# A change to a kernel

A Trainium2 kernel in raw Bass. Each change is traced through the code before it is run; then its result is given, and at the end why.

## The inputs

The reference program's inputs, by name, type and shape:

~~~text
L0_attn_hidden_states: float32 [1, 1024, 512]
L0_attn_up_w: float32 [128, 512]
L0_attn_gate_w: float32 [128, 512]
L0_attn_local_point: float32 [128]
L0_attn_local_approx_output: float32 [512, 128]
L0_attn_fuse_weight: float32 [512, 128, 6]
L0_attn_discount_factor: float32 [6]
L0_attn_ffn_gate_w: float32 [1248, 512]
L0_attn_ffn_up_w: float32 [1248, 512]
L0_attn_ffn_down_w: float32 [512, 1248]
L0_ffn_router_w: float32 [8, 512]
L0_ffn_router_b: float32 [8]
L0_ffn_A: float32 [8, 16, 512]
L0_ffn_Bm: float32 [8, 512, 16]
L1_attn_Wq: float32 [512, 512]
L1_attn_bq: float32 [512]
L1_attn_Wk: float32 [512, 512]
L1_attn_bk: float32 [512]
L1_attn_Wv: float32 [512, 512]
L1_attn_bv: float32 [512]
L1_attn_Wo: float32 [512, 512]
L1_attn_bo: float32 [512]
L1_ffn_base_W: float32 [512, 512]
L1_ffn_base_b: float32 [512]
L1_ffn_router_W: float32 [15, 512]
L1_ffn_router_b: float32 [15]
L1_ffn_A: float32 [8, 16, 512]
L1_ffn_B: float32 [8, 512, 16]
L1_ffn_expert_map: int32 [15]
~~~

## The kernel

This version passes the check below. Parts that the changes do not touch are left out, as marked.

~~~python
from contextlib import ExitStack
import numpy as np
import concourse.bass as bass
from concourse import mybir
F32 = mybir.dt.float32
F32R = mybir.dt.float32r
BF16 = mybir.dt.bfloat16
I32 = mybir.dt.int32
ALU = mybir.AluOpType
ACT = mybir.ActivationFunctionType
AX = mybir.AxisListType
P = 128
TOK, D = 1024, 512
KD = D // P
NT = TOK // P
HALF = TOK // 2
# ... lines 17 to 29 left out
HEADS, HD = 32, 16
GH = 4
GROUPS = HEADS // GH
QK_ROWS = 3 * HD
SIDE = 64
ST_ROWS = QK_ROWS + 2
STACKS = 3
HEAD_ORDER = (0, 2, 1, 3)
DEN_COLS = GH * HALF // P
EPS = 1e-5
MASKED = -1.0e30
# ... lines 41 to 45 left out
RES_AT = {name: n for n, name in enumerate(RESIDENT)}
def weight_items():
    items, arrays = [], []
    def add(dest, name):
# ... lines 50 to 52 left out
    for half in range(2):
        add("ring", "gate_up")
        for c in range(FC):
            add("ring", f"ffn{c}")
            if half == 0:
                add("resident", f"res{c}")
    for m in range(KD):
        add("ring", f"qk{m}")
    add("ring", "lora1")
    for n in range(2):
        add(f"v{n}", f"wv{n}")
    for n in range(2):
        add(f"base{n}", f"base{n}")
    for n in range(2):
        add(f"wo{n}", f"wo{n}")
    return items, arrays
ITEMS, ARRAYS = weight_items()
def lay_out_weights(w):
# ... lines 71 to 77 left out
    at = {name: n for n, name in enumerate(ARRAYS)}
# ... lines 79 to 105 left out
    for n, name in enumerate(RESIDENT):
# ... lines 107 to 113 left out
    for name, a in (("wv", w["L1_attn_Wv"]), ("base", w["L1_ffn_base_W"]), ("wo", w["L1_attn_Wo"])):
        t = kxm(a)
        for n in range(2):
            put(f"{name}{n}", 0, t[:, 2 * n:2 * n + 2])
    router1 = np.zeros((P, KD, ROUTES_PAD), np.float32)
    router1[:, :, :ROUTES] = kxm(w["L1_ffn_router_W"])
    return out, router1
VEC_POINT, VEC_ROUTER0, VEC_ROUTER1, VEC_Q, VEC_K, VEC_V = 0, 1, 2, 3, 3 + KD, 3 + 2 * KD
VECS = VEC_V + KD
QSTEPS = [(0, j) for j in range(HT)] + [(1, j) for j in range(NT)]
STEPS = len(QSTEPS)
# ... lines 125 to 137 stand in the diff
DIVIDE_AT[GROUPS - 1, STEPS - 2] = (KD - 1, 0)
OUT_AT = {0: (GROUPS - 1, 2), 1: (GROUPS - 1, 5)}
OUT_PARTS = 2 * (KD - 1)
X_AFTER = (3, 4)
def step_width(s):
    half, j = QSTEPS[s]
    return HALF - max(0, P * j - HALF * half)
def per_bank(s):
    return 2 if step_width(s) <= 2 * P else 1
def score_bank(s, place):
    hh = HEAD_ORDER[place]
    return (place, 0) if per_bank(s) == 1 else (hh // 2, hh % 2)
def banks_before(g, s):
    per_group = [GH // per_bank(n) for n in range(STEPS)]
# ... lines 152 to 178 stand in the diff
        if g == g0 and 0 <= part < OUT_PARTS:
            todo.append(("o", k, part))
    return todo
def psum_users():
    users = [("x", 0), ("x", 1)]
    for half in range(2):
        users += [("s", half), ("f", half * FC), ("l", half)]
        for c in range(1, FC):
            users.append(("f", half * FC + c))
            if c in X_AFTER:
# ... lines 189 to 199 stand in the diff
def build(nc, stream, router1, x_in, vec, bias_rows, discount, expert_map, heads_dram, max_dram, u_dram, den_dram, out):
    nodes = ExitStack()
    with nodes:
        def sem(name):
            return nodes.enter_context(nc.semaphore(name))
# ... lines 205 to 211 stand in the diff
        stage = sb(nodes, "stage", [P, 2, SLOT])
        ring_hi = sb(nodes, "ring_hi", [P, 2, SLOT], F32R)
        ring_lo = sb(nodes, "ring_lo", [P, 2, SLOT], F32R)
        stats = sb(nodes, "stats", [P, NT, 6])
        mean_var = sb(nodes, "mean_var", [P, NT, 2])
        rstd = sb(nodes, "rstd", [P, NT])
        eps_col = sb(nodes, "eps_col", [P, 1])
        vec_sb = sb(nodes, "vec_sb", [P, VECS])
        disc = sb(nodes, "disc", [P, ORDERS])
        ratio = sb(nodes, "ratio", [P, ORDERS])
        logit = sb(nodes, "logit", [P, NT, ROUTES_PAD])
        prob = sb(nodes, "prob", [P, NT, ROUTES_PAD])
        rest = sb(nodes, "rest", [P, NT, ROUTES_PAD])
        chosen = sb(nodes, "chosen", [P, NT, ROUTES_PAD])
        top = sb(nodes, "top", [P, NT, 8])
        rowmax = sb(nodes, "rowmax", [P, NT])
        norm = sb(nodes, "norm", [P, NT])
        gate = sb(nodes, "gate", [P, NT, NE])
        map_i = sb(nodes, "map_i", [P, ROUTES], I32)
        map_f = sb(nodes, "map_f", [P, ROUTES])
        expert_id = sb(nodes, "expert_id", [P, NE])
        onehot = sb(nodes, "onehot", [P, NE, ROUTES])
        rw_stage = sb(nodes, "rw_stage", [P, KD * ROUTES_PAD])
        rw_hi = sb(nodes, "rw_hi", [P, KD, ROUTES_PAD], F32R)
        rw_lo = sb(nodes, "rw_lo", [P, KD, ROUTES_PAD], F32R)
# ... lines 237 to 256 left out
        nodes.enter_context(block1)
        qst = sb(block1, "qst", [P, STACKS, 2, TOK], F32R)
        kst = sb(block1, "kst", [P, STACKS, 2, TOK], F32R)
# ... lines 260 to 266 left out
        maxcol = sb(block1, "maxcol", [P, 2, GH, NT])
        maxrest = sb(block1, "maxrest", [P, 2, GH, NT // 2])
        negm = sb(block1, "negm", [GH * NT, 2, 2, P], F32R)
# ... lines 270 to 277 left out
        slot = [nodes.enter_context(nc.psum_tensor(f"slot{n}", [P, 2, 512], F32)) for n in range(2)]
        bank = [nodes.enter_context(nc.psum_tensor(f"bank{n}", [P, 512], F32)) for n in range(4)]
        S = {name: sem(name) for name in (
            "ident_ready const_ready x_landed0 x_landed1 x_landed2 x_landed3 vec_landed "
# ... lines 282 to 288 left out
            "v_done v_free y_done y_free "
            "max_ready max_free max_joined m_ready m_hi m_free "
# ... lines 291 to 295 left out
        def queries(g):
            return qst[:, g % STACKS]
        def keys(g):
            return kst[:, g % STACKS]
        def head_rows(hh, rows):
            side = hh // 2
            return slice(SIDE * side, SIDE * side + rows)
        def slot_of(user):
            return slot[USERS[USER_AT[user]][1][0] // 2]
        def bank_of(user):
            n = USERS[USER_AT[user]][1][0]
            return slot[n // 2][:, n % 2, :]
        def freed(user):
            n = USER_AT[user]
            waits = []
            for b in USERS[n][1]:
                before = [u for u, at in USERS[:n] if b in at]
                if before:
                    kind, k = before[-1]
                    waits.append((S["t_lo"], 7 * k + 1) if kind == "s" else (S[f"{kind}_free"], k + 1))
# ... lines 316 to 319 left out
        def x_bank(q, n):
            return slot_of(("x", q))[:, n, :] if q < 6 else bank[2 * (q - 6) + n][:, :]
        def o_bank(t):
            return slot_of(("o", t // 2))[:, t % 2, :] if t < 4 else bank[t - 4][:, :]
        def wait_slot(pe, user):
            for f in freed(user):
                pe.wait_ge(*f)
        item_at, ring_at = {}, {}
        for n, (dest, name) in enumerate(ITEMS):
            item_at[(name, sum(1 for d, m in ITEMS[:n] if m == name))] = n
# ... lines 330 to 365 left out
        block = nodes.enter_context(nc.Block())
        @block.sync
        def _(sp):
# ... lines 369 to 380 left out
            def stack(g):
                m, z = g // 2, g % 3
                if g >= 3:
                    sp.wait_ge(S["st_ready"], banks_before(g - 2, 0))
                if g < STACKS:
                    sp.wait_ge(S["blank"], g + 1)
                for n, which in enumerate("qk"):
                    sp.wait_ge(S[f"{which}_stored"], 32 * (m + 1))
                    for side in range(2):
                        first = heads_dram[m, n, GH * (g % 2) + 2 * side]
                        st = queries(g) if which == "q" else keys(g)
                        for row, rows in ((0, 2 * HD), (2 * HD, HD)) if which == "q" else ((0, HD), (HD, 2 * HD)):
                            at = SIDE * side + row
                            sp.dma_start(st[at:at + rows].bitcast(F32),
                                         bass.AP(first.tensor, first.offset,
                                                 [[TOK, rows], [2 * HD * TOK, 2], [1, TOK]])
                                         ).then_inc(S[f"stacks{z}"], 16)
            def store(which, m):
                sp.wait_ge(S[f"{which}_free"], m + 1)
                for part in range(2):
                    first = heads_dram[m, "qk".index(which), 0, part * HD]
                    sp.dma_start(bass.AP(first.tensor, first.offset, [[2 * HD * TOK, 2 * GH], [TOK, HD], [1, TOK]]),
                                 nat[which, part].bitcast(F32)).then_inc(S[f"{which}_stored"], 16)
            def neg_max(g):
                sp.wait_ge(S["m_free"], g + 1)
                first = max_dram[g, 0]
                sp.dma_start(bass.AP(first.tensor, first.offset, [[P, GH * NT], [GH * TOK, 2], [1, P]]),
                             negm[:, g % 2].bitcast(F32)).then_inc(S["negm_stored"], 16)
                sp.wait_ge(S["negm_stored"], 16 * (g + 1))
                for side in range(2):
                    first = max_dram[g, 0, 2 * side]
                    at = SIDE * side + QK_ROWS
                    sp.dma_start(queries(g)[at:at + 2].bitcast(F32),
                                 bass.AP(first.tensor, first.offset, [[GH * TOK, 2], [1, 2 * TOK]])
                                 ).then_inc(S[f"negm_landed{g % 2}"], 16)
            def gather(g, half):
# ... lines 417 to 424 left out
                to = (slice(GH * HD * (g % 2), GH * HD * (g % 2 + 1)), slice(half * HALF, (half + 1) * HALF))
                sp.dma_start(u_all[to], bass.AP(u_dram.tensor, u_dram[e, 0].offset, [[32 * HALF, GH], [1, HD * HALF]])
                             ).then_inc(S[f"u_landed{half}"], 16)
                sp.dma_start(den[:, half, :],
                             bass.AP(u_dram.tensor, u_dram[e, HD].offset,
                                     [[32 * HALF, GH], [DEN_COLS, P // GH], [1, DEN_COLS]])
                             ).then_inc(S[f"den_landed{half}"], 16)
            def spread_den(g, half):
# ... lines 433 to 437 left out
                to = (slice(GH * HD * (g % 2), GH * HD * (g % 2 + 1)), slice(half * HALF, (half + 1) * HALF))
                sp.dma_start(den_all[to], bass.AP(den_dram.tensor, den_dram[e, 0].offset,
                                                  [[HALF, GH], [0, HD], [1, HALF]])
                             ).then_inc(S[f"u_landed{half}"], 16)
            for m, name in enumerate(("lora1", "wv0", "wv1", "base0")):
                store("q", m)
                store("k", m)
                weights(item_at[(name, 0)])
# ... lines 446 to 457 stand in the diff
                    if s == LAG + 3 and g > 0:
                        spread_den(g - 1, 1)
                    if s == HT + LAG:
# ... lines 461 to 467 stand in the diff
                sp.dma_start(out[t], x_sb[:, t, :]).then_inc(S["stored"], 16)
            gather(GROUPS - 1, 1)
            spread_den(GROUPS - 1, 1)
            for t in range(NT):
                store_out(t)
            sp.wait_ge(S["stored"], 16 * NT)
        @block.gpsimd
        def _(pool):
            pool.memset(ident[:], 0.0).then_inc(S["ident_ready"], 1)
            pool.wait_ge(S["ident_ready"], 1)
            pool.affine_select(out=ident[:], in_=ident[:], compare_op=ALU.not_equal, fill=1.0, base=0,
# ... lines 479 to 493 stand in the diff
            for n, row in enumerate((base_bc, bo_bc)):
                pool.dma_start(row, bias_rows[n].partition_broadcast(P)).then_inc(S["bias_landed"], 16)
            pool.memset(v_sb[:, :, :, HD:].rearrange("p t h d -> p (t h d)"), 1.0).then_inc(S["k_ones"], 1)
            pool.wait_ge(S["xn_ready"], 2 * NT)
            for g in range(STACKS):
                pool.memset(keys(g).rearrange("p b n -> p (b n)").bitcast(F32), 1.0).then_inc(S["blank"], 1)
            pool.wait_ge(S["bias_landed"], 32)
            pool.tensor_tensor(bo_bc, bo_bc, base_bc, ALU.add).then_inc(S["k_ones"], 1)
            pool.wait_ge(S["k_ones"], 2)
            for t in range(NT):
                pool.tensor_tensor(x_sb[:, t, :], x_sb[:, t, :], bo_bc, ALU.add).then_inc(S["y_biased"], 1)
            for t in range(NT):
                pool.wait_ge(S["y_free"], t + 1)
                pool.wait_ge(S["y_biased"], t + 1)
                pool.tensor_tensor(x_sb[:, t, :], x_sb[:, t, :], y_sb[t % 2], ALU.add).then_inc(S["y_added"], 1)
            for g in range(GROUPS):
                for s, (half, j) in enumerate(QSTEPS):
                    if s in DIAGONAL:
                        b = GH * (STEPS * g + s) % NPROB
                        pool.wait_ge(S["exp_done"], banks_before(g, s + 1))
                        part = probs[:, b:b + GH, 0:P]
                        pool.affine_select(out=part, in_=part, compare_op=ALU.is_ge, fill=0.0, base=0,
                                           pattern=[[0, GH], [1, P]], channel_multiplier=-1
                                           ).then_inc(S["masked"], 1)
        @block.scalar
        def _(act):
            def split_hi(n):
# ... lines 521 to 531 left out
                act.activation(destination(n)[0], stage[:, n % 2, :], ACT.Copy).then_inc(S["w_hi"], 1)
            def std(q):
                act.wait_ge(S["stat_ready"], q + 1)
                t = 2 * (q % 4)
                if q == 0:
                    act.wait_ge(S["const_ready"], 1)
                act.activation(rstd[:, t:t + 2], mean_var[:, t:t + 2, 1], ACT.Sqrt, bias=eps_col[:, 0:1]
                               ).then_inc(S["std_ready"], 1)
            def turned_hi(q):
                t = 2 * (q % 4) * P
                act.wait_ge(S["x_turned"], q + 1)
                if q < 6:
                    act.activation(xt_hi[:, :, t:t + 2 * P].rearrange("p k (t n) -> p t k n", t=2),
                                   slot_of(("x", q))[:].rearrange("p t (k n) -> p t k n", k=KD), ACT.Copy
                                   ).then_inc(S["xt_hi_ready"], 1)
                else:
                    for n in range(2):
                        last = act.activation(xt_hi[:, :, t + n * P:t + (n + 1) * P],
                                              x_bank(q, n).rearrange("p (k n) -> p k n", k=KD), ACT.Copy)
                    last.then_inc(S["xt_hi_ready"], 1)
            def term(half, o):
# ... lines 553 to 559 left out
                src = slot_of(("s", half))[:, 1, :] if o == 0 else term_f[:, o % 2, :]
                act.activation(term_hi[:, k % 3, :], src, ACT.Copy).then_inc(S["t_hi"], 1)
# ... lines 562 to 570 left out
            for half in range(2):
                term(half, 0)
                for c in range(FC):
# ... lines 574 to 583 left out
                    if c == 1:
                        act.wait_ge(S["hw_f_ready"], half + 1)
                        act.activation(hw_hi[:], lora_h[:], ACT.Copy).then_inc(S["hw_hi_ready"], 1)
# ... lines 587 to 589 left out
                    act.activation(silu[0:m, :], slot_of(("f", k))[0:m, 0, :], ACT.Silu).then_inc(S["silu_ready"], 1)
# ... lines 591 to 593 left out
                    act.activation(h_hi[0:m, c % 2, :], h_f[0:m, :], ACT.Copy).then_inc(S["h_hi_ready"], 1)
                    if c == 0:
                        act.wait_ge(S["l_a_ready"], half + 1)
                        act.activation(lora_h[:], slot_of(("l", half))[:, 0, :], ACT.Copy
                                       ).then_inc(S["lora_h_ready"], 1)
                        act.wait_ge(S["const_ready"], 2)
# ... lines 600 to 616 left out
            turned_hi(7)
            def project_hi(which, m):
                bias = vec_sb[:, VEC_Q + m:VEC_Q + m + 1] if which == "q" else vec_sb[:, VEC_K + m:VEC_K + m + 1]
                act.wait_ge(S[f"{which}_ready"], m + 1)
                if m >= 1:
                    act.wait_ge(S[f"{which}_stored"], 32 * m)
                act.activation(nat[which, 0], slot_of((which, m))[:].rearrange("p a n -> p (a n)"), ACT.Identity,
                               bias=bias).then_inc(S[f"{which}_hi"], 1)
            def neg_max_hi(g):
# ... lines 626 to 632 stand in the diff
                act.wait_ge(S["pv_done"], STEPS * g + HT + NT * half)
                if g >= 1:
                    act.wait_ge(S[f"u_stored{half}"], 16 * g)
                act.activation(u_sb[:, e % 2, :], bank[3][:], ACT.Copy).then_inc(S["u_free"], 1)
            def attn_split_hi(m, half):
                k = 2 * m + half
                act.wait_ge(S["attn_f"], k + 1)
                if k == 0:
                    act.wait_ge(S["y_done"], NT)
                at = slice(half * HALF, (half + 1) * HALF)
# ... lines 643 to 648 left out
            for m, names in enumerate((["qk2"], ["qk3"], ["lora1", "wv0"]), 1):
# ... lines 650 to 655 left out
            act.activation(lora_h1, slot_of(("a", 0))[:].rearrange("p a n -> p (a n)"), ACT.Copy
# ... lines 657 to 659 left out
            act.activation(hw1[0], hw_f1, ACT.Copy).then_inc(S["hw_hi_ready"], 1)
            act.wait_ge(S["k_ones"], 1)
            for t in range(NT):
                act.wait_ge(S["v_done"], t + 1)
                act.activation(v_sb[:, t, :, 0:HD], bank[t % 4][:].rearrange("p (h d) -> p h d", d=HD), ACT.Copy
                               ).then_inc(S["v_free"], 1)
                if t in (1, 3):
                    split_hi(item_at[(f"base{t // 2}", 0)])
            neg_max_hi(0)
            for t in range(NT):
                act.wait_ge(S["y_done"], t + 1)
# ... lines 671 to 676 stand in the diff
                        take_u(g, 0)
                    if s == LAG and g > 0:
                        take_u(g - 1, 1)
                    n, heads = step_width(s), per_bank(s)
                    if STEPS * g + s > LAG:
                        act.wait_ge(S["pv_done"], STEPS * g + s - LAG)
                    elif s == LAG:
                        act.wait_ge(S["y_added"], NT)
                    for place in range(GH // heads):
                        b = banks_before(g, s) + place
                        hh = HEAD_ORDER[place] if heads == 1 else heads * place
                        to = (GH * (STEPS * g + s) + hh) % NPROB
                        act.wait_ge(S["st_ready"], b + 1)
# ... lines 690 to 696 stand in the diff
                    if (g, s) in SPLIT_AT:
                        split_hi(item_at[(SPLIT_AT[g, s], 0)])
            take_u(GROUPS - 1, 1)
            attn_split_hi(KD - 1, 1)
        @block.tensor
        def _(pe):
            def product(out_ap, a, b, start, stop):
                pe.matmul(out_ap, a[0], b[0], start=start, stop=False)
                pe.matmul(out_ap, a[0], b[1], start=False, stop=False)
# ... lines 706 to 731 left out
            for half in range(2):
# ... lines 733 to 735 left out
                ps = slot_of(("s", half))
                wait_slot(pe, ("s", half))
                from_xt(ps[:, 0, :], w, 0, P, tok0, HALF)
                from_xt(ps[:, 1, :], w, P, 2 * P, tok0, HALF).then_inc(S["s_ready"], 1)
# ... lines 740 to 759 left out
                for c in range(FC):
# ... lines 761 to 763 left out
                    ps = slot_of(("f", k))
                    mg, mu = (FSHORT + NE, FSHORT) if c == 0 else (P, P)
                    from_xt(ps[0:mg, 0, :], w, 0, mg, tok0, HALF)
                    from_xt(ps[0:mu, 1, :], w, P, P + mu, tok0, HALF).then_inc(S["f_ready"], 1)
                    if c == 0:
                        wait_slot(pe, ("l", half))
                        pe.wait_ge(S["w_lo"], res_item("lora_a") + 1)
                        ps = slot_of(("l", half))
                        w = tuple(t.rearrange("p (k m) -> p k m", k=KD) for t in res("lora_a"))
                        from_xt(ps[:, 0, :], w, 0, P, tok0, HALF)
                        pe.wait_ge(S["lgt_ready"], half + 1)
                        for t in range(HT):
                            last = pe.transpose(ps[:, 1, t * NE:(t + 1) * NE],
# ... lines 777 to 779 left out
                    if c == 1:
                        pe.wait_ge(S["gate_ready"], half + 1)
                        ps = slot_of(("l", half))
                        for t in range(HT):
                            last = pe.transpose(ps[:, 1, t * P:(t + 1) * P],
# ... lines 785 to 798 left out
            def project(which, m, halves=range(2)):
# ... lines 800 to 803 left out
                for n in halves:
                    last = from_xt(slot_of((which, m))[:, n, :], w, at, at + P, n * HALF, HALF)
                if 1 in halves:
                    last.then_inc(S[f"{which}_ready"], 1)
            def route_logits(n):
                return from_xt(slot_of(("r", 0))[0:ROUTES_PAD, n, :], (rw_hi, rw_lo), 0, ROUTES_PAD, n * HALF, HALF)
# ... lines 810 to 826 left out
                project("q", m)
                project("k", m)
            pe.wait_ge(S["w_lo"], item_at[("lora1", 0)] + 1)
            wait_slot(pe, ("a", 0))
            n1, hi1, lo1 = ring_of("lora1")
            a1 = tuple(t[:, 0:D].rearrange("p (k m) -> p k m", k=KD) for t in (hi1, lo1))
            b1 = (hi1[:, D:], lo1[:, D:])
            for n in range(2):
                last = from_xt(slot_of(("a", 0))[:, n, :], a1, 0, P, n * HALF, HALF)
# ... lines 836 to 852 stand in the diff
                    pe.wait_ge(S["v_free"], t - 3)
# ... lines 854 to 864 stand in the diff
                if t >= 4:
                    pe.wait_ge(S["y_free"], t - 3)
# ... lines 867 to 877 stand in the diff
            wait_slot(pe, ("w", 0))
            for t in range(NT):
                last = pe.transpose(slot_of(("w", 0))[:, t // 4, t % 4 * P:(t % 4 + 1) * P],
                                    gate_x1[:, t].rearrange("p e r -> p (e r)"), ident[:])
            last.then_inc(S["w_ready"], 1)
            pe.wait_ge(S["w_lo"], item_at[("wv1", 0)] + 1)
            for t in range(NT):
                values(t)
            pe.wait_ge(S["w_lo"], item_at[("base1", 0)] + 1)
# ... lines 887 to 892 stand in the diff
                of, at = score_bank(s, place)
                b = banks_before(g, s) + of
                n = step_width(s)
                q0 = HALF * (half + 1) - n
                if at == 0 and b >= 3:
                    pe.wait_ge(S["exp_done"], b - 2)
                if b == 0:
                    pe.wait_ge(S["v_free"], NT)
                    pe.wait_ge(S["y_free"], NT)
                if s == 0 and place == 0:
                    pe.wait_ge(S[f"negm_landed{g % 2}"], 32 * (g // 2 + 1))
                rows = head_rows(hh, ST_ROWS)
                last = pe.matmul(bank[b % 3][:, at * n:(at + 1) * n], keys(g)[rows, hh % 2, j * P:(j + 1) * P],
                                 queries(g)[rows, hh % 2, q0:q0 + n], start=True, stop=True)
                if at == per_bank(s) - 1:
                    last.then_inc(S["st_ready"], 1)
            def weigh_values(k):
                g, s = k // STEPS, k % STEPS
# ... lines 911 to 917 left out
                stop = s in (HT - 1, STEPS - 1)
                for hh in range(GH):
                    last = pe.matmul(bank[3][32 * hh:32 * hh + HD + 1, c0:HALF], v_sb[:, j, GH * g + hh, :],
                                     probs[:, (GH * k + hh) % NPROB, 0:HALF - c0], start=(j == 0), stop=stop)
# ... lines 922 to 926 left out
            for g in range(GROUPS):
                for s in range(STEPS):
                    for hh in range(GH):
                        score(g, s, hh)
                        for kind, u, part in extras(g, s, hh):
                            if kind == "max":
                                maxima(u)
                            elif kind == "m":
                                turn_maxima(u)
                            elif kind == "o":
                                if part == 0:
# ... lines 938 to 940 left out
                                out_project(2 * u + part // (KD - 1), part % (KD - 1))
                        k = STEPS * g + s - LAG
                        if hh == GH - 1 and k >= 0:
                            weigh_values(k)
            for k in range(STEPS * GROUPS - LAG, STEPS * GROUPS):
                weigh_values(k)
            pe.wait_ge(S["exp_done"], banks_before(GROUPS, 0))
            pe.wait_ge(S["u_free"], 2 * GROUPS)
# ... lines 949 to 958 left out
        def _(dve):
# ... lines 960 to 992 left out
            def turned_lo(q):
                t = 2 * (q % 4) * P
                dve.wait_ge(S["xt_hi_ready"], q + 1)
                for n in range(2):
                    at = (slice(None), slice(None), slice(t + n * P, t + (n + 1) * P))
# ... lines 998 to 1002 left out
            def route(n_tok, routes, e):
                src = slot_of(("l", e))[:, 1, 0:HT * NE] if e < 2 else bank[0][:, 0:NT * ROUTES_PAD]
                w = NE if e < 2 else ROUTES_PAD
                src = src.rearrange("p (t e) -> p t e", e=w)[:, :, 0:routes]
                then(dve.tensor_reduce(rowmax[:, 0:n_tok], src, AX.X, ALU.max))
# ... lines 1008 to 1023 left out
                then(dve.tensor_reduce(norm[:, 0:n_tok], over[:, 0:n_tok, 0:routes], AX.X, ALU.add))
# ... lines 1025 to 1046 left out
            dve.wait_ge(S["const_ready"], 3)
# ... lines 1048 to 1060 left out
            def lora_weighted(half):
                dve.wait_ge(S["l_b_ready"], half + 1)
                dve.wait_ge(S["lora_h_ready"], half + 1)
                dve.tensor_tensor(lora_h[:], slot_of(("l", half))[:, 1, :], lora_h[:], ALU.mult
# ... lines 1065 to 1067 left out
            def take_out(t):
                dve.wait_ge(S["out_ready"], t + 1)
                dve.tensor_tensor(x_sb[:, t, :], bank[t % HT][:, :], x_sb[:, t, :], ALU.add
# ... lines 1071 to 1075 left out
            for half in range(2):
                ps = slot_of(("s", half))
                dve.wait_ge(S["s_ready"], half + 1)
                then(dve.tensor_scalar(delta[:], ps[:, 0, :], vec_sb[:, VEC_POINT:VEC_POINT + 1], None, ALU.subtract))
# ... lines 1080 to 1083 left out
                dve.scalar_tensor_tensor(term_f[:, 1, :], delta[:], ratio[:, 0:1], ps[:, 1, :], ALU.mult, ALU.mult
                                         ).then_inc(S["t_f"], 1)
                dve.tensor_tensor(term_lo[:, k % 3, :], ps[:, 1, :], term_hi[:, k % 3, :].bitcast(F32), ALU.subtract
# ... lines 1087 to 1090 left out
                for c in range(FC):
# ... lines 1092 to 1101 left out
                    ps = slot_of(("f", k))
                    if c == 1:
                        lora_weighted(half)
                    if c == 0:
                        dve.wait_ge(S["f_ready"], k + 1)
                        dve.tensor_scalar(lgt[FSHORT:FSHORT + NE, :], ps[FSHORT:FSHORT + NE, 0, :],
                                          vec_sb[FSHORT:FSHORT + NE, VEC_ROUTER0:VEC_ROUTER0 + 1], None, ALU.add
# ... lines 1109 to 1113 left out
                    dve.tensor_tensor(h_f[0:m, :], ps[0:m, 1, :], silu[0:m, :], ALU.mult).then_inc(S["h_f_ready"], 1)
# ... lines 1115 to 1137 left out
                            split_lo(item_at[("ffn0", 1)])
                        else:
                            split_lo(item_at[("qk1", 0)])
            for q in (6, 7):
                for t in range(2 * q - 8, 2 * q - 6):
                    take_out(t)
                statistics(q)
            for q in (6, 7):
                invert_std(q)
# ... lines 1147 to 1153 stand in the diff
            def project_lo(which, m):
                col = (VEC_Q if which == "q" else VEC_K) + m
                dve.wait_ge(S[f"{which}_hi"], m + 1)
                dve.scalar_tensor_tensor(nat[which, 1], slot_of((which, m))[:].rearrange("p a n -> p (a n)"),
                                         vec_sb[:, col:col + 1], nat[which, 0].bitcast(F32), ALU.add, ALU.subtract
                                         ).then_inc(S[f"{which}_free"], 1)
            dve.wait_ge(S["r_ready"], 1)
            dve.tensor_scalar(lgt1, slot_of(("r", 0))[0:ROUTES_PAD].rearrange("p a n -> p (a n)"),
                              vec_sb[0:ROUTES_PAD, VEC_ROUTER1:VEC_ROUTER1 + 1], None, ALU.add
# ... lines 1163 to 1171 left out
            then(dve.tensor_reduce(gate[:].rearrange("p t e -> p (t e)"),
                                   hw_f1[:, 0:NT * NE * ROUTES].rearrange("p (e n) -> p e n", n=ROUTES), AX.X, ALU.add))
            spread(gate_x1, gate, NT)
            project_lo("k", 0)
            for m, names in enumerate((["qk2"], ["qk3"], ["lora1", "wv0"]), 1):
                for name in names:
                    split_lo(item_at[(name, 0)])
                project_lo("q", m)
                project_lo("k", m)
            split_lo(item_at[("wv1", 0)])
            dve.wait_ge(S["w_ready"], 1)
            dve.wait_ge(S["a_free"], 1)
            dve.tensor_tensor(hw_f1, slot_of(("w", 0))[:].rearrange("p a n -> p (a n)"), lora_h1, ALU.mult
                              ).then_inc(S["w_free"], 1)
            dve.wait_ge(S["hw_hi_ready"], 3)
            dve.tensor_tensor(hw1[1], hw_f1, hw1[0].bitcast(F32), ALU.subtract
# ... lines 1188 to 1209 stand in the diff
                dve.wait_ge(S[f"den_landed{half}"], 16 * (g + 1))
                dve.reciprocal(den[:, half, :], den[:, half, :]).then_inc(S["den_inverted"], 1)
            def divide(m, half):
                k = 2 * m + half
                at = slice(half * HALF, (half + 1) * HALF)
                dve.wait_ge(S[f"u_landed{half}"], 32 * (2 * m + 2))
                dve.tensor_tensor(u_all[:, at], u_all[:, at], den_all[:, at], ALU.mult).then_inc(S["attn_f"], 1)
            def attn_split_lo(m, half):
                k = 2 * m + half
                at = slice(half * HALF, (half + 1) * HALF)
                dve.wait_ge(S["attn_hi_ready"], k + 1)
                dve.scalar_tensor_tensor(attn_lo[:, m, at], u_all[:, at], vec_sb[:, VEC_V + m:VEC_V + m + 1],
                                         attn_hi[:, m, at].bitcast(F32), ALU.add, ALU.subtract
                                         ).then_inc(S["attn_lo_ready"], 1)
            for t in range(NT):
                for u in range(UNITS * t // NT, UNITS * (t + 1) // NT):
                    row_max(u)
# ... lines 1227 to 1237 stand in the diff
                            if kind == "max":
                                row_max(u)
                    if s == LAG + 2 and g > 0:
                        invert_den(g - 1, 1)
                    if s == HT + LAG + 2:
                        invert_den(g, 0)
                    if (g, s) in DIVIDE_AT:
                        divide(*DIVIDE_AT[g, s])
                    if (g, s - 2) in DIVIDE_AT:
# ... lines 1247 to 1250 left out
            invert_den(GROUPS - 1, 1)
            def take_out_project(t):
                dve.wait_ge(S["o_ready"], t + 1)
                dve.tensor_tensor(x_sb[:, t, :], o_bank(t), x_sb[:, t, :], ALU.add).then_inc(S["out_sb_ready"], 1)
# ... lines 1255 to 1261 left out
def kernel(**inputs):
# ... lines 1263 to 1273 left out
    arrays = {
        "stream": stream, "router1": router1.reshape(P, -1),
        "x": np.ascontiguousarray(w["L0_attn_hidden_states"].reshape(NT, P, D)), "vec": vec,
        "bias_rows": np.stack([w["L1_ffn_base_b"], w["L1_attn_bo"]]),
# ... lines 1278 to 1280 left out
    args = [nc.dram_tensor(f"in_{n}", a.shape, mybir.dt.from_np(a.dtype), kind="ExternalInput").ap()
            for n, a in arrays.items()]
    y = nc.dram_tensor("out_y", (NT, P, D), F32, kind="ExternalOutput").ap()
    heads_dram = nc.dram_tensor("heads_dram", (KD, 2, 2 * GH, 2 * HD, TOK), F32).ap()
    max_dram = nc.dram_tensor("max_dram", (GROUPS, 2, GH, TOK), F32).ap()
    u_dram = nc.dram_tensor("u_dram", (2 * GROUPS, P, HALF), F32).ap()
    den_dram = nc.dram_tensor("den_dram", (2 * GROUPS, GH, HALF), F32).ap()
# ... lines 1288 to 1290 left out
~~~

## The check

Each version is built for the chip and then run in the instruction-level simulator with its race detector on. The run must end, and the outputs must be finite and agree with the reference within bounds. A version can fail by a data race, a semaphore race, a deadlock, NaN or inf, wrong values, a read of memory that it has not written, or a refusal by the build. The simulator fills memory that was never written with NaN and refuses most reads of bytes that still belong to an earlier tile. The race detector takes semaphore waits and drains, with what follows from them, as order. Queue order serves between TensorE's matmuls and transposes, except in the row-tile case below; on another engine it does not order a compute instruction's write after an earlier compute instruction's read, whatever the distance. It also counts as data races, when nothing orders them, two engines on one PSUM bank and 32-partition quadrant, reads included; two matmuls from different row tiles of one tiling mode into one bank and quadrant; and two Pool instructions in which different Q7 cores both read or both write the same 16 partitions, the cores being counted from each operand's start partition. A wait on an engine's compute instruction covers its earlier compute instructions. Most reads of SBUF or PSUM bytes last written under another tensor's name are refused, padding included.

## Change 1, to the kernel above

~~~diff
--- before.py
+++ after.py
@@ -125,13 +125,18 @@
 DIAGONAL = [s for s, (half, j) in enumerate(QSTEPS) if j >= HT * half]
 LAG = 2
 NPROB = GH * (LAG + 1)
-MAX_UNITS = [(i, hh, c, min(512, (i + 1) * P - c)) for i in range(NT) for c in range(0, (i + 1) * P, 512)
-             for hh in HEAD_ORDER]
+def max_units():
+    units = []
+    for i in range(NT):
+        for c in range(0, (i + 1) * P, 512):
+            n = min(512, (i + 1) * P - c)
+            units += [(i, (0, 1), c, n)] if n <= 2 * P else [(i, (0,), c, n), (i, (1,), c, n)]
+    return units
+MAX_UNITS = max_units()
 UNITS = len(MAX_UNITS)
-UNIT_COST = 64
-MAX_START = 6
-MAX_END = 5
-EARLY_UNITS = KD * NT
+UNIT_COST = 128
+MAX_START = 4
+MAX_END = 3
 VECTOR_COLUMNS = 400
 SPLIT_AT = {(0, 0): "wo0", (0, 1): "wo1"}
 DIVIDE_AT = {(g, s): (g // 2 - 1, half) for g in range(2, GROUPS, 2) for half, s in ((0, 1), (1, 9))}
@@ -152,27 +157,28 @@
     return g * sum(per_group) + sum(per_group[:s])
 def max_plan():
     plan = {}
-    for g in range(1, GROUPS):
-        first = 0 if g == 1 else STEPS * (g - 2) + MAX_START + (g == 2)
+    for g in range(2, GROUPS):
+        first = 0 if g == 2 else STEPS * (g - 2) + MAX_START
         places = [(p // STEPS, p % STEPS, hh) for p in range(first, STEPS * (g - 1) + MAX_END + 1)
-                  for hh in range(GH)]
+                  for hh in (1, 3)]
         room = [GH * step_width(s) - 2 * VECTOR_COLUMNS * ((q, s) in DIVIDE_AT or (q, s) in SPLIT_AT)
                 for q, s, _ in places]
-        n = EARLY_UNITS if g == 1 else 0
-        work = sum(MAX_UNITS[u][3] + UNIT_COST for u in range(n, UNITS))
+        n = 0
+        cost = [2 * len(slots) * w + UNIT_COST for _, slots, _, w in MAX_UNITS]
+        work = sum(cost)
         done = passed = 0
         for place, r in zip(places, room):
             passed += r
             while n < UNITS and done * sum(room) < passed * work:
                 plan.setdefault(place, []).append(("max", g * UNITS + n, 0))
-                done += MAX_UNITS[n][3] + UNIT_COST
+                done += cost[n]
                 n += 1
         assert n == UNITS
     return plan
 MAX_PLAN = max_plan()
 def extras(g, s, hh):
     todo = list(MAX_PLAN.get((g, s, hh), []))
-    if g + 1 < GROUPS and (s, hh) == (MAX_END + 1, GH - 1):
+    if 1 <= g < GROUPS - 1 and (s, hh) == (MAX_END + 1, GH - 1):
         todo.append(("m", g + 1, 0))
     for k, (g0, s0) in OUT_AT.items():
         part = GH * (s - s0) + hh
@@ -189,11 +195,11 @@
                 users.append(("x", 2 + 2 * half + X_AFTER.index(c)))
     users += [("r", 0)] + [(which, m) for m in range(KD) for which in ("q", "k")]
     users += [("a", 0), ("w", 0)]
+    for g in range(2):
+        users += [("max", UNITS * g + u) for u in range(UNITS)] + [("m", g)]
+    users += [(kind, k) for g in range(GROUPS) for s in range(STEPS) for hh in range(GH)
+              for kind, k, _ in extras(g, s, hh) if kind != "o"]
     users = [(user, (2 * (n % 2), 2 * (n % 2) + 1)) for n, user in enumerate(users)]
-    single = [("max", u) for u in range(UNITS)] + [("m", 0)] + [("max", UNITS + u) for u in range(EARLY_UNITS)]
-    single += [(kind, k) for g in range(GROUPS) for s in range(STEPS) for hh in range(GH)
-               for kind, k, _ in extras(g, s, hh) if kind != "o"]
-    users += [(user, (n % 4,)) for n, user in enumerate(single)]
     return users + [(("o", n), (2 * n, 2 * n + 1)) for n in range(2)]
 USERS = psum_users()
 USER_AT = {u: n for n, (u, _) in enumerate(USERS)}
@@ -205,7 +211,8 @@
         def sb(stack, name, shape, dt=F32):
             return stack.enter_context(nc.sbuf_tensor(name, shape, dt))
         ident = sb(nodes, "ident", [P, P])
-        causal = sb(nodes, "causal", [P, NT * P], BF16)
+        late_row = sb(nodes, "late_row", [P, 2, P], BF16)
+        late_key = sb(nodes, "late_key", [P, 2, P], BF16)
         x_sb = sb(nodes, "x_sb", [P, NT, D])
         xt_hi = sb(nodes, "xt_hi", [P, KD, TOK], F32R)
         xt_lo = sb(nodes, "xt_lo", [P, KD, TOK], F32R)
@@ -446,12 +453,14 @@
                 if m in (1, 2):
                     stack(m - 1)
             weights(item_at[("base1", 0)])
+            stack(2)
             neg_max(0)
+            neg_max(1)
             for name in ("wo0", "wo1"):
                 weights(item_at[(name, 0)])
             for g in range(GROUPS):
                 for s in range(STEPS):
-                    if s == 0 and g + 2 < GROUPS:
+                    if s == 0 and g >= 1 and g + 2 < GROUPS:
                         stack(g + 2)
                     if s == LAG and g > 0:
                         gather(g - 1, 1)
@@ -461,7 +470,7 @@
                         gather(g, 0)
                     if s == HT + LAG + 3:
                         spread_den(g, 0)
-                    if s == MAX_END + 2 and g + 1 < GROUPS:
+                    if s == MAX_END + 2 and 1 <= g < GROUPS - 1:
                         neg_max(g + 1)
             def store_out(t):
                 sp.wait_ge(S["out_sb_ready"], t + 1)
@@ -479,15 +488,23 @@
                                pattern=[[-1, P]], channel_multiplier=1).then_inc(S["ident_ready"], 1)
             pool.memset(eps_col[:], EPS).then_inc(S["const_ready"], 1)
             pool.memset(prob[:], -1.0).then_inc(S["const_ready"], 1)
-            pool.memset(causal[:], 0.0).then_inc(S["const_ready"], 1)
+            for part in range(2):
+                rows = slice(SIDE * part, SIDE * part + SIDE)
+                pool.memset(late_row[rows].rearrange("p a n -> p (a n)"), 0.0).then_inc(S["const_ready"], 1)
+                pool.memset(late_key[rows].rearrange("p a n -> p (a n)"), 0.0).then_inc(S["const_ready"], 1)
             pool.dma_start(vec_sb[:], vec).then_inc(S["vec_landed"], 16)
             pool.dma_start(disc[:], discount.partition_broadcast(P)).then_inc(S["vec_landed"], 16)
             pool.dma_start(map_i[:], expert_map.partition_broadcast(P)).then_inc(S["vec_landed"], 16)
             pool.dma_start(rw_stage[:], router1).then_inc(S["vec_landed"], 16)
-            pool.wait_ge(S["const_ready"], 3)
-            pool.affine_select(out=causal[:, (NT - 1) * P:], in_=causal[:, (NT - 1) * P:], compare_op=ALU.is_ge,
-                               fill=MASKED, base=0, pattern=[[-1, P]], channel_multiplier=1
-                               ).then_inc(S["const_ready"], 1)
+            pool.wait_ge(S["const_ready"], 6)
+            for part in range(2):
+                rows = slice(SIDE * part, SIDE * part + SIDE)
+                pool.affine_select(out=late_row[rows], in_=late_row[rows], compare_op=ALU.not_equal, fill=1.0,
+                                   base=0, pattern=[[SIDE, 2], [-1, P]], channel_multiplier=1
+                                   ).then_inc(S["const_ready"], 1)
+                pool.affine_select(out=late_key[rows], in_=late_key[rows], compare_op=ALU.is_ge, fill=MASKED,
+                                   base=0, pattern=[[SIDE, 2], [-1, P]], channel_multiplier=1
+                                   ).then_inc(S["const_ready"], 1)
             pool.iota(expert_id[:], pattern=[[1, NE]], base=0, channel_multiplier=0,
                       allow_small_or_imprecise_dtypes=True).then_inc(S["const_ready"], 1)
             pool.wait_ge(S["out_free"], 8)
@@ -626,7 +643,7 @@
                 act.wait_ge(S["m_ready"], g + 1)
                 if g >= 2:
                     act.wait_ge(S["negm_stored"], 16 * (g - 1))
-                act.activation(negm[:, g % 2, 0, :], bank_of(("m", g))[0:GH * NT, 0:P], ACT.Copy, scale=-1.0
+                act.activation(negm[:, g % 2, 0, :], slot_of(("m", g))[0:GH * NT, 0, 0:P], ACT.Copy, scale=-1.0
                                ).then_inc(S["m_hi"], 1)
             def take_u(g, half):
                 e = 2 * g + half
@@ -671,6 +688,7 @@
                 if t >= 2:
                     act.wait_ge(S["y_added"], t - 1)
                 act.activation(y_sb[t % 2], bank[t % 4][:, :], ACT.Copy).then_inc(S["y_free"], 1)
+            neg_max_hi(1)
             for g in range(GROUPS):
                 for s, (half, j) in enumerate(QSTEPS):
                     if s == HT + LAG:
@@ -690,7 +708,7 @@
                         act.activation(probs[:, to:to + heads, 0:n],
                                        bank[b % 3][:, 0:heads * n].rearrange("p (h n) -> p h n", n=n),
                                        ACT.Exp, scale=HD ** -0.5).then_inc(S["exp_done"], 1)
-                    if s == MAX_END + 1 and g + 1 < GROUPS:
+                    if s == MAX_END + 1 and 1 <= g < GROUPS - 1:
                         neg_max_hi(g + 1)
                     if (g, s - 1) in DIVIDE_AT:
                         attn_split_hi(*DIVIDE_AT[g, s - 1])
@@ -836,17 +854,33 @@
             last.then_inc(S["a_ready"], 1)
             def maxima(u):
                 g = u // UNITS
-                i, hh, c, n = MAX_UNITS[u % UNITS]
+                i, slots, c, n = MAX_UNITS[u % UNITS]
                 wait_slot(pe, ("max", u))
                 if u % UNITS == 0:
-                    pe.wait_ge(S[f"stacks{g % 3}"], 128 * (g // 3 + 1))
-                rows = head_rows(hh, QK_ROWS)
-                pe.matmul(bank_of(("max", u))[:, 0:n], queries(g)[rows, hh % 2, i * P:(i + 1) * P],
-                          keys(g)[rows, hh % 2, c:c + n], start=True, stop=True).then_inc(S["max_ready"], 1)
+                    pe.wait_ge(S[f"stacks{g % STACKS}"], 128 * (g // STACKS + 1))
+                    if g == 0:
+                        pe.wait_ge(S["const_ready"], 10)
+                diagonal = c + n == (i + 1) * P
+                ps = slot_of(("max", u))
+                for k, sl in enumerate(slots):
+                    for side in range(2):
+                        rows = slice(SIDE * side, SIDE * side + QK_ROWS)
+                        last = pe.matmul(ps[:, side, k * n:(k + 1) * n], queries(g)[rows, sl, i * P:(i + 1) * P],
+                                         keys(g)[rows, sl, c:c + n], start=(k == 0),
+                                         stop=(k == len(slots) - 1 and not diagonal), skip_group_check=True)
+                if diagonal:
+                    for part in range(2):
+                        for side in range(2):
+                            rows = slice(SIDE * side, SIDE * side + SIDE)
+                            for k in range(len(slots)):
+                                last = pe.matmul(ps[:, side, (k + 1) * n - P:(k + 1) * n], late_row[rows, part, :],
+                                                 late_key[rows, part, :], start=False,
+                                                 stop=(part == 1 and k == len(slots) - 1), skip_group_check=True)
+                last.then_inc(S["max_ready"], 1)
             def turn_maxima(g):
                 pe.wait_ge(S["max_joined"], g + 1)
                 wait_slot(pe, ("m", g))
-                pe.transpose(bank_of(("m", g))[0:GH * NT, 0:P],
+                pe.transpose(slot_of(("m", g))[0:GH * NT, 0, 0:P],
                              maxcol[:, g % 2].rearrange("p h i -> p (h i)"), ident[:]).then_inc(S["m_ready"], 1)
             def values(t):
                 if t >= 4:
@@ -854,11 +888,9 @@
                 for k in range(KD):
                     last = product(bank[t % 4][:, :], tuple(x[:, k, t * P:(t + 1) * P] for x in xt),
                                    tuple(x[:, k, :] for x in v_w), k == 0, k == KD - 1)
-                    if k == KD - 1:
-                        last.then_inc(S["v_done"], 1)
-                    p = GH * t + k
-                    for u in range(UNITS * p // (KD * NT), UNITS * (p + 1) // (KD * NT)):
-                        maxima(u)
+                last.then_inc(S["v_done"], 1)
+                for u in range(UNITS * t // NT, UNITS * (t + 1) // NT):
+                    maxima(u)
             def linear(t):
                 if t == 0:
                     pe.wait_ge(S["v_free"], NT)
@@ -867,11 +899,10 @@
                 for k in range(KD):
                     product(bank[t % 4][:, :], tuple(x[:, k, t * P:(t + 1) * P] for x in xt),
                             tuple(x[:, k, :] for x in base_w), k == 0, False)
-                    if t == 0 and k == 1:
-                        turn_maxima(0)
-                        maxima(UNITS)
-                    if t > 0 or k > 0:
-                        maxima(UNITS + 4 * t + k)
+                if t == 0:
+                    turn_maxima(0)
+                for u in range(UNITS + UNITS * t // NT, UNITS + UNITS * (t + 1) // NT):
+                    maxima(u)
                 product(bank[t % 4][:, :], tuple(x[:, t * P:(t + 1) * P] for x in hw1), b1, False, True
                         ).then_inc(S["y_done"], 1)
             pe.wait_ge(S["gate_ready"], 3)
@@ -887,6 +918,7 @@
             pe.wait_ge(S["hw1_ready"], 1)
             for t in range(NT):
                 linear(t)
+            turn_maxima(1)
             def score(g, s, place):
                 half, j = QSTEPS[s]
                 hh = HEAD_ORDER[place]
@@ -1147,7 +1179,7 @@
                 normalize(q)
             turned_lo(6)
             turned_lo(7)
-            dve.wait_ge(S["const_ready"], 5)
+            dve.wait_ge(S["const_ready"], 11)
             then(dve.tensor_copy(map_f[:], map_i[:]))
             then(dve.tensor_tensor(onehot[:], wide(map_f[:], (0, NE), (1, ROUTES)),
                                    wide(expert_id[:], (1, NE), (0, ROUTES)), ALU.is_equal))
@@ -1188,22 +1220,22 @@
                               ).then_inc(S["hw1_ready"], 1)
             def row_max(u):
                 g = u // UNITS
-                i, hh, c, n = MAX_UNITS[u % UNITS]
+                i, slots, c, n = MAX_UNITS[u % UNITS]
                 dve.wait_ge(S["max_ready"], u + 1)
                 if g >= 2 and u % UNITS == 0:
                     dve.wait_ge(S["m_ready"], g - 1)
-                score = bank_of(("max", u))[:, 0:n]
-                mask = (NT - 1 - i) * P + c
-                to = maxcol[:, g % 2, hh, i:i + 1] if c == 0 else maxrest[:, g % 2, hh, i - NT // 2:i - NT // 2 + 1]
-                dve.tensor_tensor_reduce(score, score, causal[:, mask:mask + n], 1.0, -3.0e38, ALU.add, ALU.max, to
-                                         ).then_inc(S["max_free"], 1)
+                scores = slot_of(("max", u))[:, :, 0:len(slots) * n].rearrange("p b (k n) -> p b k n", n=n)
+                per_head = (maxcol[:, g % 2, :, i] if c == 0 else maxrest[:, g % 2, :, i - NT // 2]
+                            ).rearrange("p (b k) -> p b k", k=2)
+                dve.tensor_reduce(per_head[:, :, slots[0]:slots[-1] + 1], scores, AX.X, ALU.max
+                                  ).then_inc(S["max_free"], 1)
                 if u % UNITS == UNITS - 1:
                     dve.wait_ge(S["max_free"], u + 1)
                     dve.tensor_tensor(maxcol[:, g % 2, :, NT // 2:], maxcol[:, g % 2, :, NT // 2:],
                                       maxrest[:, g % 2], ALU.max).then_inc(S["max_joined"], 1)
             def neg_max_lo(g):
                 dve.wait_ge(S["m_hi"], g + 1)
-                dve.scalar_tensor_tensor(negm[:, g % 2, 1, :], bank_of(("m", g))[0:GH * NT, 0:P], -1.0,
+                dve.scalar_tensor_tensor(negm[:, g % 2, 1, :], slot_of(("m", g))[0:GH * NT, 0, 0:P], -1.0,
                                          negm[:, g % 2, 0, :].bitcast(F32), ALU.mult, ALU.subtract
                                          ).then_inc(S["m_free"], 1)
             def invert_den(g, half):
@@ -1227,11 +1259,12 @@
                 if t in (2, 4):
                     split_lo(item_at[(f"base{t // 2 - 1}", 0)])
             neg_max_lo(0)
-            for u in range(UNITS, UNITS + EARLY_UNITS):
+            for u in range(UNITS, 2 * UNITS):
                 row_max(u)
+            neg_max_lo(1)
             for g in range(GROUPS):
                 for s in range(STEPS):
-                    if s == MAX_END + 2 and g + 1 < GROUPS:
+                    if s == MAX_END + 2 and 1 <= g < GROUPS - 1:
                         neg_max_lo(g + 1)
                     for hh in range(GH):
                         for kind, u, _ in extras(g, s, hh):
~~~

### Trace

1. Hunks in order.
- `max_units`: a unit is `(i, slots, c, n)` and covers both sides; `UNIT_COST` 128, `MAX_START` 4, `MAX_END` 3; `EARLY_UNITS` is gone.
- `max_plan`/`extras`: the plan starts at g=2, places hh 1 and 3; "m" only for 1≤g<7.
- `psum_users`: "max" and "m" take a whole slot (two banks), alternating.
- `causal` becomes `late_row`, `late_key` ([128,2,128] bf16).
- SP: `stack(2)` and `neg_max(1)` move before the loop, with guards adjusted.
- Pool: four memsets and four `affine_select`s on partition halves; `const_ready` counts change.
- ACT: reads `slot_of(("m", g))`; `neg_max_hi(1)` before the loop.
- PE: `maxima` rewritten with mask matmuls; units placed in `values` and `linear`; `turn_maxima(1)` added.
- DVE: wait 11; `row_max` is a `tensor_reduce` over two banks; `neg_max_lo(1)` added.

2. Units. i=0 (n=128) and i=1 (n=256) give one unit each; i=2 and i=3 two each; i=4 and i=5 give 2+1; i=6 and i=7 give 2+2. UNITS = 20. The widest output per bank is 2×256 or 1×512 columns, one bank. At the last place `passed == sum(room)`, so the `while` drains every unit and the assert holds.

3. `const_ready`. eps_col 1, prob 2, four memsets 3 to 6, `pool.wait_ge(..., 6)`, four selects 7 to 10, iota 11. PE waits 10 before its first read of `late_*`; DVE waits 11 before reading `expert_id`. The unchanged DVE wait of 3 still covers eps_col and prob. The memsets write every byte of both new tensors before the selects read them. SBUF shrinks from 2048 to 1024 bytes per partition for the masks.

4. Pool neighbours. Do different Q7 cores write the same 16 partitions with nothing between? The Trainium skill, GPSIMD Engine Reference, states that consecutive Pool instructions are no barrier between cores: each core starts the next instruction once its own share is done. The check counts cores from each operand's start partition.
- `pool.memset(eps_col[:], EPS)` and `pool.memset(prob[:], -1.0)` start at partition 0, so partitions 64 to 79 are written by core 4, and so on up to core 7 for 112 to 127.
- With part=1, `rows = slice(64, 128)`. `pool.memset(late_row[rows]...)` starts at 64, so partitions 64 to 79 are written by core 0, and 112 to 127 by core 3.
- The diff prints the lines between `memset(prob)` and this memset: only the two part=0 memsets, with no wait and no drain. The wait of 6 comes after all of them.
- The pattern repeats: the part=1 `affine_select` on `late_key[64:128]` (cores 0 to 3) is followed directly by `pool.iota(expert_id[:], ...)`, which writes 64 to 127 with cores 4 to 7.
The bytes differ, but the rule is worded on partitions and includes read against read, so it does not ask for shared bytes. As worded, this pair is a data race on every schedule, in the prologue. Part 0 against part 1 touch disjoint partitions, and memset against select on one half is ordered by the wait of 6.

5. Mask values. With the channel counted from the operand's start, `late_row[p,part,n]` is 1 where n = p+64·part, and `late_key[p,part,n]` is MASKED where n > p+64·part. The sum over p and part gives MASKED for key > query in the diagonal block. Whether the channel is relative or absolute the Trainium skill does not say. If absolute, side 1 would leave queries 0 to 63 unmasked, and the maximum would still be finite and at least as large as the true one. −1e30 fits bf16, and each row keeps its diagonal key unmasked.

6. Accumulation in `maxima`. Unit 1: slots (0,1), n=256. With k=0, `start=True` writes columns 0:256 of each side's bank. With k=1, `start=False` writes 256:512. The Trainium skill, PSUM — Partial Sum Buffer, states that a first matmul clears the written-bits of the whole bank and that a later one on disjoint columns overwrites. The mask matmuls then add on 128:256 and 384:512, where the bits are set. Unit 19: c=512, n=512, diagonal, mask on 384:512.

7. Row tiles. Side 0 (rows 0:48, then 0:64) always writes `ps[:, 0]`; side 1 (64:112, 64:128) always writes `ps[:, 1]`. No bank receives two row tiles within a unit. Reuse of a slot passes through `wait_slot`, and `freed` loops over both banks. `max_ready` sits on the last matmul, and a wait on it covers the earlier ones.

8. PSUM users against PE order. `values(t)` issues units 0-1, 2-4, up to 17-19. `linear(0)` issues m0 and units 20-21, and so on to unit 39; then m1. This is the USERS order. Unit 20 waits `max_free` 20 and unit 21 waits `m_free` 1, given by `neg_max_lo(0)` after `neg_max_hi(0)`, which ACT issues before its y loop. `neg_max_hi(1)` follows the y loop, and PE's `turn_maxima(1)` needs only `max_joined` 2 and its slot. No cycle forms. DVE reads one slot while PE writes the other.

9. Steady state, STEPS = 12. g=2 units run over steps 0 to 15 and g=3 from step 16, so `max_ready` rises in u order. At group 1, s=4, unit 60 can precede m2. Its `row_max` waits `m_ready` ≥ 2, met by m1, which is the last reader of `maxcol[:, 1]`. m2 at (1,4,3) is taken by ACT at s=4 and by DVE at the head of s=5, ahead of the units that wait on `m_free` 3. The last, m7, comes at group 6; the "o" users follow in group 7.

10. `row_max` indices. `per_head` is [128, side, slot] with hh = 2·side + slot, agreeing with `head_rows` and `hh % 2`. For i≥4, both c=0 and c=512 write both slots, so `maxcol` and `maxrest` are filled before the join, which waits `max_free` u+1.

11. SP. `stack(2)` waits `blank` 3 and `q_stored`/`k_stored` 64; PE waits `stacks2` ≥ 128 at unit 40. `stack(3)` is issued at g=1 behind `st_ready` for all of group 0. `neg_max(1)` waits `m_free` 2 and `negm_stored` 32, and score(1) waits `negm_landed1` 32. It writes rows 48-49 and 112-113, which `maxima` does not read. Which earlier tensors share bytes with `qst` is in lines left out, as is DVE's place for splitting wo0.

12. Weighing. Counts, slot order, accumulation and indices close in steps 2, 3 and 6 to 11. The open finding is step 4: `memset(prob[:])` from partition 0 and `memset(late_row[64:128])` from partition 64, with no wait between them, met at the start of the Pool stream. If the detector demands common bytes, the version would pass. On the rule as worded, the forecast is a data race on Pool.

Verdict before the run: it fails with a data race (chance of passing: 36 in 100).

### Result

The version failed with a data race.

~~~text
RaceCondition: Serialization hazard (Pool instruction with Q7 core 4 writing SBUF partitions 64-79 then Pool instruction with Q7 core 0 writing SBUF partitions 64-79): the earlier instruction is Pool instruction #9 and engine Pool is only synchronized with Pool instructions through #5 when the current instruction issues; two Q7 cores both reading, or both writing, the same 16 SBUF partitions at the same time can corrupt data and hang the Pool engine (seen on trn2 hardware). Make the Pool engine wait for the earlier instruction's completion before it issues the current one.
Earlier instruction:
I-468 :  PL Memset out=[dt.float32@prob_set:[[128, 128], [1, 128]]] mode=Const constant=3212836864  update:S[const_ready]++1
Current instruction:
I-471 :  PL Memset out=[dt.bfloat16@late_row_set+16384:[[256, 64], [1, 256]]] mode=Const constant=0  update:S[const_ready]++1
~~~

## Trying a fix

Step 4 found it: #9 is the `prob` memset, with core 4 on partitions 64-79, and I-471 is the `late_row` memset from 64, with core 0. The repair needs completion waits there and at step 4's other meeting, before `pool.iota(expert_id[:], ...)`.

~~~diff
--- before.py
+++ after.py
@@ -489,4 +489,5 @@
             pool.memset(eps_col[:], EPS).then_inc(S["const_ready"], 1)
             pool.memset(prob[:], -1.0).then_inc(S["const_ready"], 1)
+            pool.wait_ge(S["const_ready"], 2)
             for part in range(2):
                 rows = slice(SIDE * part, SIDE * part + SIDE)
@@ -506,4 +507,5 @@
                                    base=0, pattern=[[SIDE, 2], [-1, P]], channel_multiplier=1
                                    ).then_inc(S["const_ready"], 1)
+            pool.wait_ge(S["const_ready"], 10)
             pool.iota(expert_id[:], pattern=[[1, NE]], base=0, channel_multiplier=0,
                       allow_small_or_imprecise_dtypes=True).then_inc(S["const_ready"], 1)
~~~

The wait for 2 covers `eps_col`, `prob` and the earlier `ident` work; the wait for 10 covers all four selects before `iota` uses cores 4 to 7 on partitions 64 to 127. No count changes and Pool itself has already issued every counted increment, so neither wait can block. The remaining risk is a hidden fault further on, in the mask's channel numbering or the new PSUM schedule, which the trace found consistent. Chance of passing: 86 in 100.

The patched version passed the check.

The pass confirms both waits together as the cure; neither was tried alone, and the patched version was not run on a chip. Each wait does hold Pool until the counted work has completed; what it cannot do is deadlock. The memset race is gone, and all half-height clears and selects stay. The wait for 2 stands before the part=0 clears, which start at partition 0 as `prob` does and did not need it, so their overlap with the `prob` memset is given up. The mask's channel numbering stays unsettled.

## Why change 1 failed

The deciding rule comes from the message: two Q7 cores must not both write, or both read, the same 16 partitions at once, even in different tensors. The kernel before the change was protected because `memset(prob[:])`, `memset(causal[:])`, the select on `causal` and `iota` all start at partition 0, so the same core serves each block.

The Trainium skill, GPSIMD Engine Reference, agrees that consecutive Pool instructions are no barrier between cores. The message says that such a pair can corrupt data and hang the Pool engine, as seen on trn2 hardware; this version was not run on a chip.

The trace in hindsight. The forecast of a data race was right, and step 4 decided it.

The result settles the doubt in step 12: common bytes are not required. The second pair in step 4, the part=1 select on `late_key` followed by `iota`, was not reached by the failing run; the patched version separates it with the wait for 10. Step 11 rested in part on left-out lines. Step 5 guessed a relative channel; the patched version keeps those selects, and its pass does not settle the point, since step 5 argued that both readings give a usable maximum.

To carry over. When a change adds or moves a Pool compute instruction whose operand starts at a partition other than 0, or removes a wait near one, count the Q7 cores from each operand's start for it and for the Pool instructions not ordered against it. Check that a completion wait or a drain separates any two in which different cores both read or both write the same 16 partitions, even in different tensors.
